# A change to a kernel

A Trainium2 kernel in raw Bass. Each change is traced through the code before it is run; then its result is given, and at the end why.

## The inputs

From the reference program:

~~~python
kernel_name = 'mk_conv_seq_d4_conv_nchw512_r2_d8dd5d'
~~~

The reference program's inputs, by name, type and shape:

~~~text
x: float32 [16, 256, 32, 32]
L0_conv_Wq: float32 [128, 256]
L0_conv_bq: float32 [128]
L0_conv_Wk: float32 [128, 256]
L0_conv_bk: float32 [128]
L0_conv_Wv: float32 [128, 256]
L0_conv_bv: float32 [128]
L0_conv_Wr: float32 [256, 128]
L0_conv_br: float32 [256]
L0_conv_gamma: float32 [256]
L0_conv_beta: float32 [256]
L0_conv_running_mean: float32 [256]
L0_conv_running_var: float32 [256]
L1_conv_gn_scale: float32 [256]
L1_conv_gn_bias: float32 [256]
L1_conv_w_qkv: float32 [768, 256]
L1_conv_b_qkv: float32 [768]
L1_conv_w_proj: float32 [256, 256]
L1_conv_b_proj: float32 [256]
L2_conv_norm1_w: float32 [256]
L2_conv_norm1_b: float32 [256]
L2_conv_kv_w: float32 [512, 256]
L2_conv_kv_b: float32 [512]
L2_conv_norm2_w: float32 [256]
L2_conv_norm2_b: float32 [256]
L2_conv_out_w: float32 [256, 256]
L2_conv_out_b: float32 [256]
L3_conv_bias: float32 [256]
L3_conv_up_filter: float32 [12]
L3_conv_down_filter: float32 [12]
~~~

## The kernel

This version passes the check below. Parts that the changes do not touch are left out, as marked.

~~~python
from contextlib import ExitStack
import concourse.bass as bass
from concourse import mybir
ALU = mybir.AluOpType
ACT = mybir.ActivationFunctionType
AX_X = mybir.AxisListType.X
F32 = mybir.dt.float32
F32R = mybir.dt.float32r
B, C, H, W = 16, 256, 32, 32
P = 128
CT = C // P
N = H * W
HALF = N // 2
NT = N // P
CR = C // 2
Q4 = 4
HEADS, DH = 8, 32
GROUPS4 = HEADS // Q4
UNITS = GROUPS4 * 2
STACK = 3 * DH
# ... lines 21 to 24 left out
REACH = 3
# ... lines 26 to 28 left out
VEC = {}
for _name, _n in (("bq", 1), ("bk", 1), ("bv", 1), ("br", CT), ("gamma", CT), ("beta", CT), ("mean", CT), ("var", CT),
                  ("gn1_scale", CT), ("gn1_bias", CT), ("b_qk", 2 * GROUPS4), ("b_proj", CT),
                  ("gn2_scale", CT), ("gn2_bias", CT), ("gn3_scale", CT), ("gn3_bias", CT)):
    VEC[_name] = (sum(n for _, n in VEC.values()), _n)
# ... lines 34 to 45 stand in the diff
    48: ["up0", "up1"], 49: ["up2", "up3"], 50: ["up4", "up5"], 51: ["up6", "up7"],
    52: ["dn00"], 53: ["dn01"], 54: ["dn02"], 55: ["dn03"],
# ... lines 48 to 50 left out
OF_B, OF_J = ("q1", "k1", "v1"), ("l0", "corr", "soft", "av", "wr", "stats1", "norm1", "q0", "k0", "v0")
FIRST = [name for names in SIDE.values() for name in names if name.startswith(OF_J)]
def beside(n, i, j):
    for name in SIDE.get(n, ()):
        if name == "copy_x" or name.startswith(OF_B) or (i is not None and not name.startswith(OF_J)) \
                or (j is not None and name.startswith(OF_J)):
            yield name
START = 1
class Signal:
    def __init__(self, sem, per_image, size=1):
        self.sem, self.per_image, self.size = sem, per_image, size
    def __call__(self, image, k):
        image, away = image if isinstance(image, tuple) else (image, 0)
        return image * (self.per_image * self.size) + ((away * self.per_image + k) * self.size + START)
def number(image):
    return image[0] + image[1] if isinstance(image, tuple) else image
def chain_kernel(nc, x, weights, vectors, rows, filters, consts, out):
    with ExitStack() as ctx:
        def sb(name, shape, dt=F32, over=None):
            return (over or ctx).enter_context(nc.sbuf_tensor(name, shape, dt))
        looped = []
        def signal(name, per_image, size=1):
            made = Signal(ctx.enter_context(nc.semaphore(name)), per_image, size)
            if per_image:
                looped.append(made)
            return made
        ps = ctx.enter_context(nc.psum_tensor("ps", [P, 8, HALF], F32))
        wq0 = sb("wq0", [P, CT, 3 * CR])
# ... lines 79 to 102 left out
        gve = sb("gve", [P, 3, CT])
        rstd = sb("rstd", [P, 3, CT])
# ... lines 105 to 124 stand in the diff
            hi1 = sb("hi1", [P, 2, N], F32R, over=own)
            lo1 = sb("lo1", [P, 2, N], F32R, over=own)
# ... lines 127 to 157 left out
        def v(name, i=0):
            at = VEC[name][0]
            return vec[:, at + i:at + i + 1]
        def vv(name):
            at, n = VEC[name]
            return vec[:, at:at + n]
        def both(at=6):
# ... lines 165 to 169 left out
        prep_p = signal("prep_p", 0)
# ... lines 171 to 175 left out
        corr0 = signal("corr0", 1)
# ... lines 177 to 181 left out
        av0 = signal("av0", 1)
# ... lines 183 to 193 left out
        lo1_ok = signal("lo1_ok", 8)
        stack_ok = [signal(f"stack_ok{g}", 6 * Q4, 16) for g in range(GROUPS4)]
        v1_mm = signal("v1_mm", 2)
# ... lines 197 to 214 stand in the diff
        xn2_ok = signal("xn2_ok", 2)
        ones2 = signal("ones2", 1)
# ... lines 217 to 243 left out
        o3_ok = signal("o3_ok", 2)
        stored = signal("stored", 2, 16)
# ... lines 246 to 256 stand in the diff
            with eng.Fori(1, B - 1) as b:
                period((b, 0), (b, -1), (b, 1))
            period(B - 1, B - 2, None)
            last(B - 1)
        def copied(eng, n, *images):
            if n % 4 or not isinstance(images[0], tuple):
                return images
            register = eng.alloc_register(f"image_at_step{n}")
# ... lines 265 to 272 stand in the diff
        @block.sync
        def _(sp):
            for made in looped:
                sp.sem_inc(made.sem, START)
            for dst, src in loads:
                sp.dma_start(dst[:, 0:WIN] if dst is dn_h else dst[tuple(slice(None) for _ in dst.shape)], src).then_inc(consts_in.sem, 16)
            def load(j):
                for ct in range(CT):
                    sp.dma_start(xb[:, ct, :], x[number(j), ct * P:(ct + 1) * P, :]).then_inc(x_in.sem, 16)
            def copy_x(b, i, j):
                if i is not None:
                    sp.wait_ge(xn2_ok.sem, xn2_ok(i, 2))
                sp.dma_start(xa[:, :, :], xb[:, :, :]).then_inc(xa_in.sem, 16)
                if j is not None:
                    sp.wait_ge(xa_in.sem, xa_in(b, 1))
                    load(j)
            def stack(b, before, g, part):
                sp.wait_ge(hi1_ok.sem, hi1_ok(b, 2 * (2 * g + part + 1)))
                sp.wait_ge(lo1_ok.sem, lo1_ok(b, 2 * (2 * g + part + 1)))
                if before is not None:
                    sp.wait_ge(s_mm.sem, s_mm(before, STEPS * Q4 // 2 * (g + 1)))
                for h in range(Q4):
                    for r, of in enumerate(((hi1, lo1, hi1), (hi1, hi1, lo1))[part]):
                        at = slice(DH * r, DH * r + DH)
                        src = of[DH * h:DH * h + DH, part, :]
                        if part:
                            sp.dma_start(ks[at, g * Q4 + h, :].bitcast(F32), src.bitcast(F32))\
                              .then_inc(stack_ok[g].sem, 16)
                        else:
                            sp.dma_start(qs[at, 2 * g:2 * g + 2, h, :].bitcast(F32),
# ... lines 303 to 309 stand in the diff
                sp.wait_ge(o3_ok.sem, o3_ok(i, ct + 1))
                sp.dma_start(out[number(i), ct * P:(ct + 1) * P, :], o3[:, ct, :]).then_inc(stored.sem, 16)
            def side(name, b, i, j):
                if name == "copy_x":
                    copy_x(b, i, j)
                elif name in ("q1", "k1"):
                    stack(b, i, 1, int(name == "k1"))
                elif name in ("q0", "k0"):
                    stack(j, b, 0, int(name == "k0"))
                elif name in ("dn03", "dn13"):
                    store(i, int(name[2]))
# ... lines 321 to 333 left out
            def last(i):
                for names in SIDE.values():
                    for name in names:
                        if not name.startswith(OF_B + OF_J) and name != "copy_x":
                            side(name, None, i, None)
            periods(sp, first, period, last)
            sp.wait_ge(stored.sem, stored(B, 0))
        @block.gpsimd
        def _(pool):
            pool.memset(minus_half[:, :], -0.5).then_inc(prep_p.sem, 1)
            pool.wait_ge(prep_p.sem, 1)
            pool.memset(ks[STACK:STACK + 1, :, :].bitcast(F32), 1.0).then_inc(prep_p.sem, 1)
# ... lines 346 to 368 stand in the diff
                        if not name.startswith(OF_B + OF_J):
                            side(name, None, i, None)
            periods(pool, first, period, last)
        @block.vector
        def _(dve):
            dve.wait_ge(consts_in.sem, 16 * len(loads))
            dve.wait_ge(prep_p.sem, PREP_P)
            done = 0
            def prepared(ins):
                nonlocal done
                done += 1
                ins.then_inc(prep_v.sem, 1)
# ... lines 381 to 384 left out
            for r in range(WIN):
                ins = dve.tensor_scalar(dn_m[:, r * W:(r + 1) * W], dn_w[:, :], dn_h[:, r:r + 1], None, ALU.mult)
# ... lines 387 to 392 left out
            dve.wait_ge(prep_v.sem, done)
            prepared(dve.tensor_tensor(add0[:, :], add0[:, :], inv0[:, :], ALU.mult))
            dve.wait_ge(prep_v.sem, done)
            dve.tensor_tensor(add0[:, :], add0[:, :], vv("beta"), ALU.add).then_inc(prep_v.sem, 1)
            assert done + 1 == PREP_V + 1, done
            dve.wait_ge(prep_v.sem, done + 1)
# ... lines 399 to 406 left out
            def stats(n, i, src, ct):
                step, last = stepper(n, i, ct)
                for half in range(2):
                    ins = dve.bn_stats(st6[:, n, ct, half, :], src[:, ct, half * HALF:(half + 1) * HALF])
# ... lines 411 to 415 left out
                for ct in range(CT):
                    ins = dve.bn_aggr(mv[:, n, ct, :], st6[:, n, ct, :, :])
# ... lines 418 to 444 left out
            def turn(j, m):
                dst, pattern = ((qT0, "p (h w) -> p h w"), (kT0, "p (h w) -> p h w"), (vT0, "p (h w) -> p w h"))[m]
                dve.wait_ge(l0_sb.sem, l0_sb(j, m + 1))
                dve.transpose(dst[:, :, :], slots0[:, m % 2, :].rearrange(pattern, h=H)).then_inc(tr0.sem, 1)
# ... lines 449 to 456 left out
            def weights0(j):
# ... lines 458 to 461 left out
                dve.reciprocal(sum0[:, :], sum0[:, :]).then_inc(sum0_ok.sem, 1)
            def result0(j):
                dve.wait_ge(sum0_ok.sem, sum0_ok(j, 2))
                dve.wait_ge(av0.sem, av0(j, 1))
                dve.tensor_tensor(y0, ps[:, 6:8, :].rearrange("p a (c n) -> p (a c) n", n=32),
                                  sum0[:, :].unsqueeze(2).to_broadcast([P, 32, 32]), ALU.mult).then_inc(y0_ok.sem, 1)
# ... lines 468 to 470 left out
            def residual0(j, ct):
                dve.wait_ge(wr_mm.sem, wr_mm(j, ct + 1))
                dve.scalar_tensor_tensor(out=xb[:, ct, :], in0=both(), scalar=inv0[:, ct:ct + 1], in1=xb[:, ct, :],
                                         op0=ALU.mult, op1=ALU.add).then_inc(res0.sem, 1)
                dve.wait_ge(res0.sem, res0(j, ct + 1))
                dve.tensor_scalar(xb[:, ct, :], xb[:, ct, :], add0[:, ct:ct + 1], None, ALU.add).then_inc(x1_ok.sem, 1)
            def low(b, g, part):
                k = 2 * g + part
                for hf in range(2):
                    at = slice(hf * HALF, (hf + 1) * HALF)
                    dve.wait_ge(hi1_ok.sem, hi1_ok(b, 2 * k + hf + 1))
                    dve.scalar_tensor_tensor(out=lo1[:, part, at], in0=ps[:, 6 + hf, :], scalar=v("b_qk", k),
                                             in1=hi1[:, part, at].bitcast(F32), op0=ALU.add, op1=ALU.subtract)\
                        .then_inc(lo1_ok.sem, 1)
            def values_in(b, g):
                dve.wait_ge(v1_mm.sem, v1_mm(b, g + 1))
                for m in range(2):
                    dve.tensor_tensor(vo[:, 4 * m:4 * m + 4, g * Q4:(g + 1) * Q4, 0:DH],
                                      ps[:, 6 + m, :].rearrange("p (s h d) -> p s h d", s=4, d=DH),
                                      rowc[:, g * P:(g + 1) * P].rearrange("p (s h d) -> p s h d", s=1, d=DH)
                                      .to_broadcast([P, 4, Q4, DH]), ALU.add).then_inc(v1_ok.sem, 1)
            def max_steps(b, m, pair):
                k = 4 * (2 * (m % 2) + pair) + m % NT // 2
# ... lines 494 to 532 stand in the diff
                dve.scalar_tensor_tensor(out=xa[:, ct, :], in0=both(), scalar=v("b_proj", ct), in1=xa[:, ct, :],
                                         op0=ALU.add, op1=ALU.add).then_inc(x2_ok.sem, 1)
            def kv_in(i, m):
                if m == 0:
                    dve.memset(v2[:, :, C:C + 1], 1.0).then_inc(ones2.sem, 1)
                for t in (2 * m, 2 * m + 1):
                    dve.wait_ge(kv_mm.sem, kv_mm(i, t + 1))
                    dve.tensor_tensor(k2[:, t, :], ps[:, 6 + t % 2, 0:C], rowc[:, C:2 * C], ALU.add).then_inc(kv_ok.sem, 1)
                    dve.tensor_tensor(v2[:, t, 0:C], ps[:, 6 + t % 2, C:2 * C], rowc[:, 2 * C:3 * C],
                                      ALU.add).then_inc(kv_ok.sem, 1)
            def k_maxima(i, b, m):
# ... lines 544 to 547 left out
                dve.tensor_reduce(cmx[:, m * P:(m + 1) * P], k2[:, :, m * P:(m + 1) * P].rearrange("p t d -> p d t"),
                                  AX_X, ALU.max).then_inc(cmx_ok.sem, 1)
            def q_maxima(m):
                at = slice(4 * m, 4 * m + 4)
                dve.tensor_reduce(rmx[:, at], k2[:, at, :], AX_X, ALU.max, negate=True).then_inc(rmx_ok.sem, 1)
# ... lines 553 to 559 left out
            def k_less_max(i, m):
                at = slice(4 * m, 4 * m + 4)
                dve.wait_ge(cmb_ok.sem, cmb_ok(i, 1))
                dve.wait_ge(qe_ok.sem, qe_ok(i, 4 * m + 4))
                dve.tensor_tensor(k2[:, at, :], k2[:, at, :], cmx[:, :].unsqueeze(1).to_broadcast([P, 4, C]),
                                  ALU.subtract).then_inc(ksub.sem, 1)
# ... lines 566 to 591 left out
            def side(name, b, i, j):
# ... lines 593 to 664 left out
            def first():
                for name in FIRST:
                    side(name, None, None, 0)
                for m in range(NT):
                    max_steps(0, m, 0)
# ... lines 670 to 676 stand in the diff
            def period(b, i, j):
# ... lines 678 to 686 stand in the diff
                        if m < STEPS:
# ... lines 688 to 702 stand in the diff
                    for name in names:
                        if not name.startswith(OF_B + OF_J):
                            side(name, None, i, None)
            periods(dve, first, period, last)
        @block.scalar
        def _(act):
            act.wait_ge(consts_in.sem, 16 * len(loads))
            act.wait_ge(prep_v.sem, PREP_V + 1)
            def exponentials(b, i, n, pair):
                for h in (2 * pair, 2 * pair + 1):
                    k = Q4 * n + h
                    if h == 0:
                        if n > 0:
# ... lines 716 to 734 stand in the diff
                    act.wait_ge(stack_ok[1].sem, stack_ok[1](b, 6 * Q4))
                if m == 2:
                    act.wait_ge(tr0.sem, tr0(j, 1))
                act.activation(slots0[:, m % 2, :], both(), ACT.Identity, bias=v(("bq", "bk", "bv")[m]))\
                    .then_inc(l0_sb.sem, 1)
            def high(b, g, part):
                k = 2 * g + part
                for hf in range(2):
# ... lines 743 to 745 left out
                    act.activation(hi1[:, part, hf * HALF:(hf + 1) * HALF], ps[:, 6 + hf, :], ACT.Identity,
                                   bias=v("b_qk", k)).then_inc(hi1_ok.sem, 1)
            def side(name, b, i, j):
                digit = int(name[-1]) if name[-1].isdigit() else None
                if name in ("l0q", "l0k", "l0v"):
                    qkv0(j, b, "qkv".index(name[2]))
                elif name == "soft1":
                    act.wait_ge(sub0.sem, sub0(j, 1))
                    act.activation(e0, e0, ACT.Exp).then_inc(exp0.sem, 1)
                elif name in ("q0", "k0"):
                    high(j, 0, int(name == "k0"))
                elif name in ("q1", "k1"):
                    high(b, 1, int(name == "k1"))
                elif name in ("qe0", "qe1"):
                    act.wait_ge(rmx_ok.sem, rmx_ok(i, digit + 1))
                    for t in range(4 * digit, 4 * digit + 4):
                        act.activation(qe[:, t, :], k2[:, t, :], ACT.Exp, bias=rmx[:, t:t + 1],
                                       accum_out=qsum[:, t:t + 1]).then_inc(qe_ok.sem, 1)
                elif name in ("kexp0", "kexp1"):
                    at = slice(4 * digit, 4 * digit + 4)
                    act.wait_ge(ksub.sem, ksub(i, digit + 1))
                    act.activation(k2[:, at, :], k2[:, at, :], ACT.Exp).then_inc(ke_ok.sem, 1)
                elif name in ("o20", "o21"):
                    act.wait_ge(o2_mm.sem, o2_mm(i, digit + 1))
                    act.activation(o2[:, digit, :], both(), ACT.Copy).then_inc(o2_ok.sem, 1)
                elif name == "gelu":
                    act.wait_ge(gn_v[2].sem, gn_v[2](i, 12))
                    for ct in range(CT):
                        act.activation(o2[:, ct, :], o2[:, ct, :], ACT.Gelu, bias=gb[:, 2, ct:ct + 1],
                                       scale=ga[:, 2, ct:ct + 1]).then_inc(g2_ok.sem, 1)
                elif name.startswith("up"):
                    f = int(name[2:])
                    act.wait_ge(up_mm.sem, up_mm(i, f + 1))
                    act.activation(up3[:, 4 * (f % 8):4 * (f % 8) + 4, :].rearrange("p s c -> p (s c)"),
                                   ps[:, 6 + f % 2, :], ACT.Relu, scale=(1.0 - SLOPE) * ROOT2).then_inc(relu_ok.sem, 1)
                elif name in ("dn03", "dn13"):
                    ct = int(name[2])
                    act.wait_ge(dn_mm.sem, dn_mm(i, ct + 1))
                    act.activation(o3[:, ct, :], both(), ACT.Copy).then_inc(o3_ok.sem, 1)
# ... lines 785 to 811 stand in the diff
                            side(name, None, i, None)
            periods(act, first, period, last)
        @block.tensor
        def _(pe):
            pe.wait_ge(consts_in.sem, 16 * len(loads))
            pe.wait_ge(prep_p.sem, PREP_P)
            pe.wait_ge(prep_v.sem, PREP_V + 1)
            def product(dst, pairs):
                for n, (lhsT, rhs) in enumerate(pairs):
                    ins = pe.matmul(dst, lhsT, rhs, start=(n == 0), stop=(n == len(pairs) - 1))
                return ins
            def both_halves(weights, src, signal):
                for hf in range(2):
                    ins = product(ps[:, 6 + hf, :], [(w, s[:, hf * HALF:(hf + 1) * HALF]) for w, s in zip(weights, src)])
                ins.then_inc(signal.sem, 1)
# ... lines 827 to 831 left out
            def logits(b, n, pair, i):
                u, s = n // NT, n % NT
                for h in (2 * pair, 2 * pair + 1):
                    k = Q4 * n + h
                    if k >= 2:
                        pe.wait_ge(p_ok.sem, p_ok(b, k - 1))
                    elif i is not None:
                        pe.wait_ge(p_ok.sem, p_ok(i, STEPS * Q4 + k - 1))
                    if s == 0 and h == 0:
                        pe.wait_ge(row_in.sem, row_in(b, u + 1))
                    pe.matmul(ps[:, k % 2, :], ks[0:STACK + 1, (u // 2) * Q4 + h, s * P:(s + 1) * P],
                              qs[0:STACK + 1, u, h, :], start=True, stop=True).then_inc(s_mm.sem, 1)
            def max_products(b, m, pair, i=None):
                u, s = m // NT, m % NT
                if m in (0, STEPS // 2) and pair == 0:
                    pe.wait_ge(stack_ok[u // 2].sem, stack_ok[u // 2](b, 6 * Q4))
# ... lines 848 to 884 stand in the diff
                ins.then_inc(av_mm.sem, 1)
            def qkv0(b, i, j, m):
                if m == 0:
# ... lines 888 to 890 left out
                    elif b is not None:
                        pe.wait_ge(v1_ok.sem, v1_ok(b, 4))
# ... lines 893 to 897 left out
            def scores0(i, j, q):
# ... lines 899 to 902 left out
                for c in range(8 * q, 8 * q + 8):
                    for r in range(Q4):
                        at = slice(32 * r, 32 * r + 32)
                        ins = pe.matmul(ps[at, 6 + c // 16, 32 * (c % 16):32 * (c % 16) + 32],
                                        qT0[at, :, c], kT0[at, :, c], start=True, stop=True)
                if q == Q4 - 1:
                    ins.then_inc(corr0.sem, 1)
            def values0(i, j, q):
# ... lines 911 to 916 left out
                for c in range(8 * q, 8 * q + 8):
                    for r in range(Q4):
                        at = slice(32 * r, 32 * r + 32)
                        ins = pe.matmul(ps[at, 6 + c // 16, 32 * (c % 16):32 * (c % 16) + 32],
                                        pT0[at, c, :], vT0[at, :, c], start=True, stop=True)
                if q == Q4 - 1:
                    ins.then_inc(av0.sem, 1)
# ... lines 924 to 931 left out
            def qk1(b, i, g, part):
# ... lines 933 to 937 left out
                elif part == 0:
                    pe.wait_ge(v1_ok.sem, v1_ok(b, 2))
                    if i is not None:
                        pe.wait_ge(o3_ok.sem, o3_ok(i, 0))
                for hf in range(2):
                    if part == 1:
                        pe.wait_ge(lo1_ok.sem, lo1_ok(b, 2 * (k - 1) + hf + 1))
                    if part == 1 and hf == 1 and g == 0 and i is not None:
                        pe.wait_ge(gn_v[2].sem, gn_v[2](i, 6))
# ... lines 947 to 954 stand in the diff
                    ins = product(ps[:, 6 + t // 4, (t % 4) * P:(t % 4 + 1) * P],
                                  [(xn1[:, kt, t * P:(t + 1) * P], wv1[:, kt, g * P:(g + 1) * P]) for kt in range(CT)])
                ins.then_inc(v1_mm.sem, 1)
# ... lines 958 to 964 stand in the diff
                else:
                    pe.wait_ge(x2_ok.sem, x2_ok(i, 1))
                both_halves([wp1[:, kt, ct * P:(ct + 1) * P] for kt in range(CT)], channel_tiles(att1), proj_mm)
# ... lines 968 to 975 left out
            def maxima_turned(i):
                pe.wait_ge(cmx_ok.sem, cmx_ok(i, CT))
                for ct in range(CT):
                    ins = pe.transpose(ps[:, 6, ct * P:(ct + 1) * P], cmx[:, ct * P:(ct + 1) * P], ident[:, :])
                ins.then_inc(cmt_mm.sem, 1)
            def maxima_spread(i):
                pe.wait_ge(cmc_ok.sem, cmc_ok(i, 1))
                for ct in range(CT):
                    ins = pe.matmul(ps[:, 7, ct * P:(ct + 1) * P], cmc[:, ct:ct + 1].to_broadcast([P, P]),
                                    ident[:, :], start=True, stop=True)
                ins.then_inc(cmb_mm.sem, 1)
# ... lines 987 to 993 left out
            def q_turned(i, j, m):
# ... lines 995 to 1000 left out
                for hf in range(2):
                    if m == 1:
                        pe.wait_ge(qc_ok.sem, qc_ok(i, 1 + hf))
                    for t in range(4):
                        ins = pe.transpose(ps[:, 6 + hf, t * P:(t + 1) * P], qe[:, 4 * hf + t, m * P:(m + 1) * P],
# ... lines 1006 to 1015 left out
            def z_product(i, j, m):
# ... lines 1017 to 1022 left out
                for s in range(2):
                    at = slice((2 * m + s) * P, (2 * m + s + 1) * P)
# ... lines 1025 to 1027 left out
                    for kt in range(CT):
                        ins = pe.matmul(ps[:, 6 + m % 2, s * C + kt * P:s * C + (kt + 1) * P], xn2[:, kt, at],
                                        ident[:, :], start=False, stop=True, skip_group_check=True)
                ins.then_inc(z_mm.sem, 1)
            def up(i, f):
# ... lines 1033 to 1039 left out
                for m in range(4):
# ... lines 1041 to 1043 left out
                    ins = product(ps[:, 6 + f % 2, m * P:(m + 1) * P],
                                  [(up_m[:, k, :], z3[:, s, ct * P:(ct + 1) * P]) for s, k in tiles])
                ins.then_inc(up_mm.sem, 1)
            def down(i, ct, part):
                if part == 0:
                    pe.wait_ge(up_ok.sem, up_ok(i, 8 * ct + 8))
                for t in range(8 * part, 8 * part + 8):
                    lo, hi = max(t - REACH, 0), min(t + REACH + 1, H)
                    for bank in range(2):
# ... lines 1053 to 1055 left out
                        at = (r - (t - REACH)) * W
                        ins = pe.matmul(ps[:, 6 + bank, (r - 16 * bank) * W:(e - 16 * bank) * W],
# ... lines 1058 to 1060 left out
                if part == 3:
                    ins.then_inc(dn_mm.sem, 1)
            def side(name, b, i, j):
# ... lines 1064 to 1078 left out
                elif name in ("q1", "k1"):
                    qk1(b, i, 1, int(name == "k1"))
                elif name == "v0":
                    v1(j, i, 0)
                elif name == "v1":
                    v1(b, i, 1)
# ... lines 1085 to 1092 stand in the diff
                        pe.wait_ge(lo1_ok.sem, lo1_ok(j, 2))
                    average(2, i, avg16)
                elif name.startswith("kv"):
                    kv(i, digit)
                elif name == "kmaxT":
                    maxima_turned(i)
                elif name == "spread":
                    maxima_spread(i)
                elif name in ("context0", "context1"):
# ... lines 1102 to 1112 left out
            def first():
                for name in FIRST:
                    side(name, None, None, 0)
                for m in range(NT):
# ... lines 1117 to 1123 stand in the diff
            def period(b, i, j):
                for n in range(STEPS):
                    b, i, j = copied(pe, n, b, i, j)
# ... lines 1127 to 1134 stand in the diff
                        elif j is not None:
                            max_products(j, m - STEPS, pair, b)
                        if pair == 0 and (n or i is not None):
                            of, before = (b, n - 1) if n else (i, STEPS - 1)
# ... lines 1139 to 1148 stand in the diff
                            side(name, None, i, None)
            periods(pe, first, period, last)
def kernel(x, **w):
    import numpy as np
    import concourse.bacc as bacc
    from concourse.bass_utils import run_bass_kernel_spmd
    def tiles(a):
        a = np.asarray(a)
        return np.ascontiguousarray(a.reshape(-1, P, a.shape[-1]).transpose(1, 0, 2))
# ... lines 1158 to 1163 left out
    arrays = {"x": np.ascontiguousarray(x.reshape(B, C, N))}
# ... lines 1165 to 1182 left out
    lane = np.arange(P)
    h4, w4 = lane // W, lane % W
    r, d, e = (i.reshape(-1) for i in np.meshgrid(np.arange(4), np.arange(-1, 2), np.arange(2), indexing="ij"))
    up = a[L3 + "up_filter"]
    arrays["up_h"] = toeplitz(up, 2 * (4 * d[None] + h4[:, None]) - (2 * r + e)[None] + 6)
    arrays["up_w"] = toeplitz(up, 2 * w4[:, None] - np.arange(UPH)[None] + 6)
    down = a[L3 + "down_filter"]
    e2, w2 = lane // UPH, lane % UPH
# ... lines 1191 to 1204 stand in the diff
    chain_kernel(nc, ap["x"], ap, ap["vectors"], ap["rows"], ap, ap, out)
    got = run_bass_kernel_spmd(nc, [{"in_" + k: t for k, t in arrays.items()}], core_ids=[0])
    return got.results[0]["out"].reshape(B, C, H, W)
~~~

## The check

Each version is built for the chip and then run in the instruction-level simulator with its race detector on. The run must end, and the outputs must be finite and agree with the reference within bounds. A version can fail by a data race, a semaphore race, a deadlock, NaN or inf, wrong values, a read of memory that it has not written, or a refusal by the build. The simulator fills memory that was never written with NaN and refuses most reads of bytes that still belong to an earlier tile.

## Change 1, to the kernel above

~~~diff
--- before.py
+++ after.py
@@ -34,12 +34,13 @@
 NVEC = sum(n for _, n in VEC.values())
 LEAD = 2
 STEPS = UNITS * NT
+ADDS = UNITS * 2 * (NT - 1)
 SIDE = {
-    0: ["q1"], 1: ["k1"], 3: ["proj0"], 4: ["proj1"], 5: ["stats2a"], 6: ["stats2b", "v1"], 7: ["norm2a"],
-    8: ["norm2b", "copy_x"], 9: ["kv0"], 10: ["kv1"], 11: ["kv2"], 12: ["kv3"], 13: ["kmax0"], 14: ["kmax1"],
-    15: ["kmaxT", "rmax0"], 16: ["spread", "rmax1"], 17: ["l0q", "qe0"], 18: ["l0k", "qe1"], 19: ["l0v", "ksub0"],
-    20: ["corr0", "kexp0", "ksub1"], 21: ["corr1", "kexp1"], 22: ["corr2", "corr3", "qn"], 23: ["soft0"],
-    24: ["soft1"], 25: ["context0"], 26: ["soft2", "context1"], 27: ["av0"], 28: ["av1"], 29: ["av2", "av3"],
+    0: ["q1"], 1: ["k1"], 3: ["v1"], 5: ["proj0"], 6: ["proj1"], 7: ["stats2a"], 8: ["stats2b"], 9: ["norm2a"],
+    10: ["norm2b", "copy_x"], 11: ["kv0"], 12: ["kv1"], 13: ["kv2"], 14: ["kv3"], 15: ["kmax0"], 16: ["kmax1"],
+    17: ["kmaxT", "rmax0"], 18: ["spread", "rmax1"], 19: ["l0q", "qe0"], 20: ["l0k", "qe1"], 21: ["l0v", "ksub0"],
+    22: ["corr0", "corr1", "kexp0", "ksub1"], 23: ["corr2", "corr3", "kexp1"], 24: ["qn", "soft0"], 25: ["soft1"],
+    26: ["context0"], 27: ["soft2", "context1"], 28: ["av0", "av1"], 29: ["av2", "av3"],
     31: ["qT0"], 32: ["qT1"], 33: ["wr0"], 34: ["wr1"], 35: ["o20", "stats1a"], 36: ["o21", "stats1b"],
     37: ["norm1a", "stats3a"], 38: ["norm1b", "stats3b"], 39: ["q0"], 40: ["norm3a", "k0"], 41: ["norm3b"],
     42: ["v0", "gelu"], 44: ["z0"], 45: ["z1"], 46: ["z2"], 47: ["z3"],
@@ -105,20 +106,17 @@
         ga = sb("ga", [P, 3, CT])
         gma = sb("gma", [P, 3, CT])
         gb = sb("gb", [P, 3, CT])
-        pick = sb("pick", [8 * Q4, 4, P])
+        ones = sb("ones", [P, DH])
         spare = sb("spare", [P, 1])
         xn1 = sb("xn1", [P, CT, N])
         ks = sb("ks", [P, HEADS, N], F32R)
         qs = sb("qs", [P, UNITS, Q4, HALF], F32R)
         vo = sb("vo", [P, NT, HEADS, DH])
         mxh = sb("mxh", [P, 4 * Q4, 2])
-        sumh = sb("sumh", [P, 2, 4 * Q4, 2])
-        apart = sb("apart", [P, 4 * Q4, 2])
-        rsum = sb("rsum", [P, 4 * Q4])
         stat = sb("stat", [P, 2, 4 * Q4])
         mrow = sb("mrow", [4 * Q4, P], F32R)
-        srow = sb("srow", [8 * Q4, P])
         prob = sb("prob", [P, 2, Q4, HALF])
+        total = sb("total", [P, Q4, HALF])
         recs = sb("recs", [P, HALF])
         att1 = sb("att1", [P, GROUPS4, N])
         with ExitStack() as own:
@@ -197,18 +195,17 @@
         v1_ok = signal("v1_ok", 4)
         max_mm = signal("max_mm", STEPS * Q4)
         max_ok = signal("max_ok", STEPS * Q4)
-        sum_ok = signal("sum_ok", STEPS * Q4)
-        join_v = signal("join_v", UNITS * 2)
-        apart_ok = signal("apart_ok", UNITS)
-        rec_ok = signal("rec_ok", UNITS * 3)
+        join_v = signal("join_v", UNITS)
+        total_ok = signal("total_ok", ADDS)
+        sum_mm = signal("sum_mm", UNITS)
+        raw_ok = signal("raw_ok", UNITS)
+        rec_ok = signal("rec_ok", UNITS)
         row_mm = signal("row_mm", UNITS)
-        row_ok = signal("row_ok", UNITS * 2)
+        row_ok = signal("row_ok", UNITS)
         row_in = signal("row_in", UNITS, 16)
         s_mm = signal("s_mm", STEPS * Q4)
         p_ok = signal("p_ok", STEPS * Q4)
         av_mm = signal("av_mm", STEPS)
-        spread_mm = signal("spread_mm", UNITS)
-        spread_ok = signal("spread_ok", UNITS)
         att_ok = signal("att_ok", UNITS)
         proj_mm = signal("proj_mm", 2)
         x2_ok = signal("x2_ok", 2)
@@ -246,11 +243,11 @@
         loads = [(wq0, weights["wq0"]), (wr0, weights["wr0"]), (wqk1, weights["wqk1"]), (wv1, weights["wv1"]),
                  (wp1, weights["wp1"]), (wkv2, weights["wkv2"]), (wo2, weights["wo2"]), (vec, vectors),
                  (rowc, rows), (ident, consts["ident"]), (avg8, consts["avg8"]), (avg16, consts["avg16"]),
-                 (pick, consts["pick"]),
                  (up_h, filters["up_h"]), (up_w, filters["up_w"]), (dn_h, filters["dn_h"]), (dn_w, filters["dn_w"])]
         PREP_V = 27
-        PREP_P = 5
-        MAX_BANKS = (2, 3, 5)
+        PREP_P = 6
+        MAX_BANKS = (2, 3)
+        ROW_BANK = 5
         def periods(eng, first, period, last):
             first()
             period(0, None, 1)
@@ -265,8 +262,8 @@
             eng.reg_mov(register, images[0][0])
             copy = eng.snap(register, min_val=1, max_val=B - 2)
             return [(copy, away) for _, away in images]
-        def spread_bank(t):
-            return MAX_BANKS[(Q4 * NT * ((t + 1) % UNITS) + 2) % 3]
+        def added(n, pair):
+            return (n // NT) * 2 * (NT - 1) + 2 * (n % NT - 1) + pair + 1
         def turn_at(n):
             return (n - 1) // NT + 1 if n % NT == NT - LEAD else None
         block = ctx.enter_context(nc.Block())
@@ -303,7 +300,7 @@
                                          src.bitcast(F32).rearrange("p (a n) -> p a n", a=2))\
                               .then_inc(stack_ok[g].sem, 16)
             def rows_in(b, u):
-                sp.wait_ge(row_ok.sem, row_ok(b, 2 * u + 1))
+                sp.wait_ge(row_ok.sem, row_ok(b, u + 1))
                 sp.dma_start(qs[STACK:STACK + 1, u % UNITS, :, :].bitcast(F32), mrow[:, :].bitcast(F32))\
                     .then_inc(row_in.sem, 16)
             def store(i, ct):
@@ -346,23 +343,33 @@
             pool.wait_ge(prep_p.sem, 2)
             pool.memset(stat[:, :, :], 1.0).then_inc(prep_p.sem, 1)
             pool.wait_ge(prep_p.sem, 3)
+            pool.memset(ones[:, :], 1.0).then_inc(prep_p.sem, 1)
+            pool.wait_ge(prep_p.sem, 4)
             pool.wait_ge(consts_in.sem, 16 * len(loads))
             pool.tensor_scalar(inv0[:, :], vv("var"), EPS, None, ALU.add).then_inc(prep_p.sem, 1)
-            pool.wait_ge(prep_p.sem, 4)
+            pool.wait_ge(prep_p.sem, 5)
             pool.tensor_tensor(inv0[:, :], inv0[:, :], minus_half[:, :], ALU.pow).then_inc(prep_p.sem, 1)
             def side(name, b, i, j):
                 if name in ("norm1a", "norm2a", "norm3a"):
                     n = int(name[4]) - 1
                     pool.wait_ge(gn_v[n].sem, gn_v[n](j if n == 0 else i, 9))
                     pool.tensor_tensor(rstd[:, n, :], gve[:, n, :], minus_half[:, :], ALU.pow).then_inc(gn_p[n].sem, 1)
+            def add(b, n, pair):
+                s, at = n % NT, slice(2 * pair, 2 * pair + 2)
+                pool.wait_ge(p_ok.sem, p_ok(b, Q4 * n + 2 * pair + 2))
+                pool.tensor_tensor(total[:, at, :], prob[:, 0, at, :] if s == 1 else total[:, at, :],
+                                   prob[:, n % 2, at, :], ALU.add).then_inc(total_ok.sem, 1)
             def first():
                 for name in FIRST:
                     side(name, None, None, 0)
             def period(b, i, j):
                 for n in range(STEPS):
                     b, i, j = copied(pool, n, b, i, j)
-                    for name in [*beside(2 * n, i, j), *beside(2 * n + 1, i, j)]:
-                        side(name, b, i, j)
+                    for pair in range(2):
+                        if n % NT:
+                            add(b, n, pair)
+                        for name in beside(2 * n + pair, i, j):
+                            side(name, b, i, j)
             def last(i):
                 for names in SIDE.values():
                     for name in names:
@@ -494,39 +501,24 @@
                 for e in range(2):
                     at = Q4 * m + 2 * pair + e
                     dve.wait_ge(max_mm.sem, max_mm(b, at + 1))
-                    dve.tensor_reduce(mxh[:, k, e:e + 1], ps[:, MAX_BANKS[at % 3], :], AX_X, ALU.max,
+                    dve.tensor_reduce(mxh[:, k, e:e + 1], ps[:, MAX_BANKS[at % 2], :], AX_X, ALU.max,
                                       negate=True).then_inc(max_ok.sem, 1)
             def maxima_joined(b, t):
                 dve.wait_ge(max_ok.sem, max_ok(b, Q4 * NT * (t + 1)))
                 dve.wait_ge(row_mm.sem, row_mm(b, t))
                 dve.tensor_tensor(stat[:, 0, :].bitcast(F32R), mxh[:, :, 0], mxh[:, :, 1], ALU.min).then_inc(join_v.sem, 1)
-                dve.wait_ge(join_v.sem, join_v(b, 2 * t + 1))
-                dve.tensor_tensor(apart[:, :, :], stat[:, 0, :].unsqueeze(2).to_broadcast([P, 4 * Q4, 2]), mxh[:, :, :],
-                                  ALU.subtract).then_inc(join_v.sem, 1)
-                dve.wait_ge(join_v.sem, join_v(b, 2 * t + 2))
-            def sums_joined(b, t):
-                dve.wait_ge(row_mm.sem, row_mm(b, t + 1))
-                dve.wait_ge(apart_ok.sem, apart_ok(b, t + 1))
-                dve.tensor_tensor(apart[:, :, :], apart[:, :, :], sumh[:, t % 2, :, :], ALU.mult).then_inc(rec_ok.sem, 1)
-                dve.wait_ge(rec_ok.sem, rec_ok(b, 3 * t + 1))
-                dve.tensor_tensor(rsum[:, :], apart[:, :, 0], apart[:, :, 1], ALU.add).then_inc(rec_ok.sem, 1)
-                dve.wait_ge(rec_ok.sem, rec_ok(b, 3 * t + 2))
-                dve.reciprocal(stat[:, 1, :], rsum[:, :]).then_inc(rec_ok.sem, 1)
             def rows_turned(b, t):
                 dve.wait_ge(row_mm.sem, row_mm(b, t + 1))
                 dve.wait_ge(row_in.sem, row_in(b, t))
-                dve.tensor_copy(mrow[:, :], ps[0:4 * Q4, spread_bank(t), 0:P]).then_inc(row_ok.sem, 1)
-                dve.tensor_copy(srow[:, :], ps[0:8 * Q4, spread_bank(t), 0:P]).then_inc(row_ok.sem, 1)
-            def reciprocals_in(b, u):
-                dve.wait_ge(spread_mm.sem, spread_mm(b, u + 1))
-                dve.wait_ge(att_ok.sem, att_ok(b, u))
-                dve.tensor_copy(recs[:, :], ps[:, spread_bank(u + 1), :]).then_inc(spread_ok.sem, 1)
+                dve.tensor_copy(mrow[:, :], ps[0:4 * Q4, ROW_BANK, 0:P]).then_inc(row_ok.sem, 1)
             def normalise(b, u):
                 g, th = u // 2, u % 2
-                dve.wait_ge(av_mm.sem, av_mm(b, (u + 1) * NT))
-                dve.wait_ge(spread_ok.sem, spread_ok(b, u + 1))
-                dve.tensor_tensor(att1[:, g, th * HALF:(th + 1) * HALF], ps[:, 4, :], recs[:, :],
-                                  ALU.mult).then_inc(att_ok.sem, 1)
+                at = slice(th * HALF, (th + 1) * HALF)
+                dve.wait_ge(sum_mm.sem, sum_mm(b, u + 1))
+                dve.reciprocal(recs[:, :], ps[:, ROW_BANK, :]).then_inc(rec_ok.sem, 1)
+                dve.wait_ge(rec_ok.sem, rec_ok(b, u + 1))
+                dve.wait_ge(raw_ok.sem, raw_ok(b, u + 1))
+                dve.tensor_tensor(att1[:, g, at], att1[:, g, at], recs[:, :], ALU.mult).then_inc(att_ok.sem, 1)
             def residual1(i, ct):
                 dve.wait_ge(proj_mm.sem, proj_mm(i, ct + 1))
                 dve.wait_ge(xa_in.sem, xa_in(i, 1))
@@ -670,7 +662,6 @@
                     max_steps(0, m, 1)
                 maxima_joined(0, 0)
                 rows_turned(0, 0)
-                sums_joined(0, 0)
                 for m in range(NT, NT + LEAD):
                     max_steps(0, m, 0)
                     max_steps(0, m, 1)
@@ -678,9 +669,8 @@
                 for n in range(STEPS):
                     b, i, j = copied(dve, n, b, i, j)
                     t = turn_at(n)
-                    if t is not None:
-                        if t < UNITS or j is not None:
-                            maxima_joined(b, t)
+                    if t is not None and (t < UNITS or j is not None):
+                        maxima_joined(b, t)
                         rows_turned(b, t)
                     for pair in range(2):
                         m = n + NT + LEAD
@@ -688,15 +678,12 @@
                             max_steps(b, m, pair)
                         elif j is not None:
                             max_steps(j, m - STEPS, pair)
-                        if pair == 1 and t is not None and (t < UNITS or j is not None):
-                            sums_joined(b, t)
-                        of, u = (b, n // NT - 1) if n else (i, UNITS - 1)
-                        if n % NT == 0 and pair == 0 and of is not None:
-                            normalise(of, u)
+                        if n % NT == 1 and pair == 0:
+                            of, u = (b, n // NT - 1) if n > 1 else (i, UNITS - 1)
+                            if of is not None:
+                                normalise(of, u)
                         for name in beside(2 * n + pair, i, j):
                             side(name, b, i, j)
-                        if pair == 0 and t is not None:
-                            reciprocals_in(b, t - 1)
             def last(i):
                 normalise(i, UNITS - 1)
                 for names in SIDE.values():
@@ -716,19 +703,18 @@
                             act.wait_ge(av_mm.sem, av_mm(b, n - 1))
                         elif i is not None:
                             act.wait_ge(av_mm.sem, av_mm(i, STEPS - 1))
+                    if h == 2 * pair:
+                        done = n - 1 if n % NT == 2 else n - 2
+                        if done >= 0:
+                            act.wait_ge(total_ok.sem, total_ok(b, added(done, pair)))
+                        elif i is not None:
+                            act.wait_ge(total_ok.sem, total_ok(i, added(STEPS + done, pair)))
                     act.wait_ge(s_mm.sem, s_mm(b, k + 1))
                     act.activation(prob[:, n % 2, h, :], ps[:, k % 2, :], ACT.Exp).then_inc(p_ok.sem, 1)
-            def sums(b, m, pair):
-                k = 4 * (2 * (m % 2) + pair) + m % NT // 2
-                for e in range(2):
-                    at = Q4 * m + 2 * pair + e
-                    bank = MAX_BANKS[at % 3]
-                    act.wait_ge(max_ok.sem, max_ok(b, at + 1))
-                    act.activation(ps[:, bank, :], ps[:, bank, :], ACT.Exp, bias=mxh[:, k, e:e + 1],
-                                   accum_out=sumh[:, m // NT % 2, k, e:e + 1]).then_inc(sum_ok.sem, 1)
-            def halves(b, t):
-                act.wait_ge(join_v.sem, join_v(b, 2 * t + 2))
-                act.activation(apart[:, :, :], apart[:, :, :], ACT.Exp).then_inc(apart_ok.sem, 1)
+            def unscaled(b, u):
+                g, th = u // 2, u % 2
+                act.wait_ge(av_mm.sem, av_mm(b, (u + 1) * NT))
+                act.activation(att1[:, g, th * HALF:(th + 1) * HALF], ps[:, 4, :], ACT.Copy).then_inc(raw_ok.sem, 1)
             def qkv0(j, b, m):
                 act.wait_ge(l0_mm.sem, l0_mm(j, m + 1))
                 if m == 0 and b is not None:
@@ -785,27 +771,18 @@
             def first():
                 for name in FIRST:
                     side(name, None, None, 0)
-                for m in range(NT + LEAD):
-                    sums(0, m, 0)
-                    sums(0, m, 1)
-                    if m == NT - 1:
-                        halves(0, 0)
             def period(b, i, j):
                 for n in range(STEPS):
                     b, i, j = copied(act, n, b, i, j)
                     for pair in range(2):
                         exponentials(b, i, n, pair)
-                        t = turn_at(n)
-                        if t is not None and pair == 0 and (t < UNITS or j is not None):
-                            halves(b, t)
-                        m = n + NT + LEAD
-                        if m < STEPS:
-                            sums(b, m, pair)
-                        elif j is not None:
-                            sums(j, m - STEPS, pair)
+                        of, u = (b, n // NT - 1) if n else (i, UNITS - 1)
+                        if n % NT == 0 and pair == 0 and of is not None:
+                            unscaled(of, u)
                         for name in beside(2 * n + pair, i, j):
                             side(name, b, i, j)
             def last(i):
+                unscaled(i, UNITS - 1)
                 for names in SIDE.values():
                     for name in names:
                         if not name.startswith(OF_B + OF_J):
@@ -848,37 +825,38 @@
                 head = 2 * (s % 2) + pair
                 for e in range(2):
                     k = Q4 * m + 2 * pair + e
-                    if k >= 3:
-                        pe.wait_ge(sum_ok.sem, sum_ok(b, k - 2))
+                    if k >= 2:
+                        pe.wait_ge(max_ok.sem, max_ok(b, k - 1))
                     elif i is not None:
-                        pe.wait_ge(sum_ok.sem, sum_ok(i, STEPS * Q4 - (1, 0, 2)[k]))
-                    if k % (Q4 * NT) == 2 and (u > 0 or i is not None):
-                        pe.wait_ge(spread_ok.sem, spread_ok(b, u - 1))
-                    pe.matmul(ps[:, MAX_BANKS[k % 3], :], qs[0:STACK, u, head, (s // 2) * P:(s // 2 + 1) * P],
+                        pe.wait_ge(max_ok.sem, max_ok(i, STEPS * Q4 + k - 1))
+                    pe.matmul(ps[:, MAX_BANKS[k % 2], :], qs[0:STACK, u, head, (s // 2) * P:(s // 2 + 1) * P],
                               ks[0:STACK, (u // 2) * Q4 + head, e * HALF:(e + 1) * HALF],
                               start=True, stop=True).then_inc(max_mm.sem, 1)
-            def turn(b, t, joined=True):
-                if joined:
-                    pe.wait_ge(sum_ok.sem, sum_ok(b, Q4 * NT * (t + 1)))
-                    pe.wait_ge(join_v.sem, join_v(b, 2 * t + 1))
-                else:
-                    pe.wait_ge(sum_ok.sem, sum_ok(b, Q4 * STEPS))
-                pe.wait_ge(rec_ok.sem, rec_ok(b, 3 * t))
-                pe.transpose(ps[0:8 * Q4, spread_bank(t), 0:P], stat[:, :, :].rearrange("p a k -> p (a k)"),
+            def turn(b, t, i=None):
+                pe.wait_ge(join_v.sem, join_v(b, t + 1))
+                if t >= 2:
+                    pe.wait_ge(rec_ok.sem, rec_ok(b, t - 1))
+                elif i is not None:
+                    pe.wait_ge(rec_ok.sem, rec_ok(i, UNITS + t - 1))
+                pe.transpose(ps[0:8 * Q4, ROW_BANK, 0:P], stat[:, :, :].rearrange("p a k -> p (a k)"),
                              ident[:, :]).then_inc(row_mm.sem, 1)
-            def spread(b, t):
-                pe.wait_ge(row_ok.sem, row_ok(b, 2 * t + 2))
-                for a in range(4):
-                    ins = pe.matmul(ps[:, spread_bank(t), a * P:(a + 1) * P], pick[:, a, :], srow[:, :],
+            def sums(b, u, j):
+                pe.wait_ge(total_ok.sem, total_ok(b, added(u * NT + NT - 1, 1)))
+                if u + 2 < UNITS:
+                    pe.wait_ge(row_ok.sem, row_ok(b, u + 3))
+                elif j is not None:
+                    pe.wait_ge(row_ok.sem, row_ok(j, u + 3 - UNITS))
+                for h in range(Q4):
+                    ins = pe.matmul(ps[DH * h:DH * h + DH, ROW_BANK, :], ones[:, :], total[:, h, :],
                                     start=True, stop=True)
-                ins.then_inc(spread_mm.sem, 1)
+                ins.then_inc(sum_mm.sem, 1)
             def values(b, n, i=None):
                 u, s = n // NT, n % NT
                 pe.wait_ge(p_ok.sem, p_ok(b, Q4 * n + Q4))
                 if s == 0 and n > 0:
-                    pe.wait_ge(att_ok.sem, att_ok(b, u))
+                    pe.wait_ge(raw_ok.sem, raw_ok(b, u))
                 elif n == 0 and i is not None:
-                    pe.wait_ge(att_ok.sem, att_ok(i, UNITS))
+                    pe.wait_ge(raw_ok.sem, raw_ok(i, UNITS))
                 for h in range(Q4):
                     ins = pe.matmul(ps[DH * h:DH * h + DH, 4, :], vo[:, s, (u // 2) * Q4 + h, :],
                                     prob[:, n % 2, h, :], start=(s == 0), stop=(s == NT - 1))
@@ -947,8 +925,6 @@
                     product(ps[:, 6 + hf, :], [(wqk1[:, kt, k * P:(k + 1) * P], xn1[:, kt, hf * HALF:(hf + 1) * HALF])
                                                for kt in range(CT)]).then_inc(qk1_mm.sem, 1)
             def v1(b, i, g):
-                if g == 1 and i is not None:
-                    pe.wait_ge(x2_ok.sem, x2_ok(i, 2))
                 for t in range(NT):
                     if t % 4 == 0:
                         pe.wait_ge(lo1_ok.sem, lo1_ok(b, 2 * (2 * g + 1) + t // 4 + 1))
@@ -958,7 +934,7 @@
             def proj(b, i, ct):
                 if ct == 0:
                     if b is not None:
-                        pe.wait_ge(lo1_ok.sem, lo1_ok(b, 8))
+                        pe.wait_ge(v1_ok.sem, v1_ok(b, 4))
                     else:
                         pe.wait_ge(o3_ok.sem, o3_ok(i, 0))
                     pe.wait_ge(att_ok.sem, att_ok(i, UNITS))
@@ -1085,8 +1061,7 @@
                 elif name in ("proj0", "proj1"):
                     proj(b, i, digit)
                 elif name == "norm2a":
-                    if b is not None:
-                        pe.wait_ge(v1_ok.sem, v1_ok(b, 4))
+                    pe.wait_ge(x2_ok.sem, x2_ok(i, 2))
                     average(1, i, avg16)
                 elif name == "norm3a":
                     if j is not None:
@@ -1117,7 +1092,6 @@
                     max_products(0, m, 0)
                     max_products(0, m, 1)
                 turn(0, 0)
-                pe.wait_ge(row_ok.sem, row_ok(0, 2))
                 for m in range(NT, NT + LEAD):
                     max_products(0, m, 0)
                     max_products(0, m, 1)
@@ -1127,8 +1101,10 @@
                     for pair in range(2):
                         logits(b, n, pair, i)
                         t = turn_at(n)
-                        if pair == 0 and t is not None:
-                            turn(b, t, t < UNITS or j is not None)
+                        if pair == 0 and t is not None and t < UNITS:
+                            turn(b, t, i)
+                        elif pair == 0 and t == UNITS and j is not None:
+                            turn(j, 0, b)
                         m = n + NT + LEAD
                         if m < STEPS:
                             max_products(b, m, pair)
@@ -1139,10 +1115,14 @@
                             values(of, before, i)
                         for name in beside(2 * n + pair, i, j):
                             side(name, b, i, j)
-                        if pair == 0 and t is not None:
-                            spread(b, t)
+                        if pair == 1 and n % NT == 0:
+                            if n:
+                                sums(b, n // NT - 1, j)
+                            elif i is not None:
+                                sums(i, UNITS - 1, b)
             def last(i):
                 values(i, STEPS - 1)
+                sums(i, UNITS - 1, None)
                 for names in SIDE.values():
                     for name in names:
                         if not name.startswith(OF_B + OF_J):
@@ -1191,14 +1171,10 @@
     arrays["dn_h"] = toeplitz(down, e2[:, None] - 2 * np.arange(WIN)[None] + 11)
     arrays["dn_w"] = toeplitz(down, w2[:, None] - 2 * np.arange(W)[None] + 5)
     arrays["ident"] = np.eye(P, dtype=np.float32)
-    arrays["pick"] = np.zeros((2, Q4, 4, 4, Q4, DH), np.float32)
-    for h in range(Q4):
-        for t in range(4):
-            arrays["pick"][1, h, t, t, h] = 1.0
-    arrays["pick"] = arrays["pick"].reshape(8 * Q4, 4, P)
     for name, size in (("avg8", 8), ("avg16", 16)):
         arrays[name] = np.kron(np.eye(P // size), np.full((size, size), 1.0 / size)).astype(np.float32)
-    nc = bacc.Bacc("TRN2", target_bir_lowering=False, num_devices=1)
+    nc = bacc.Bacc("TRN2", target_bir_lowering=False, num_devices=1,
+                   dynamic_dma_scratch_size=1024)
     ap = {k: nc.dram_tensor("in_" + k, t.shape, mybir.dt.from_np(t.dtype), kind="ExternalInput").ap()
           for k, t in arrays.items()}
     out = nc.dram_tensor("out", (B, C, N), F32, kind="ExternalOutput").ap()
~~~

### Trace

1. Hunks in order.
- SIDE is rescheduled; ADDS = 4·2·7 = 56.
- Buffers: `pick`, `sumh`, `apart`, `rsum` and `srow` go; `ones` [P,32] and `total` [P,4,512] come.
- Signals: `join_v`, `rec_ok` and `row_ok` shrink to UNITS per image. `total_ok`, `sum_mm` and `raw_ok` are new. `sum_ok`, `apart_ok`, `spread_mm` and `spread_ok` go.
- PREP_P becomes 6, MAX_BANKS (2, 3), ROW_BANK 5; `added` replaces `spread_bank`.
- SP: `rows_in` waits on `row_ok(b, u + 1)`.
- Pool: memset of `ones`; `add` accumulates `prob` into `total`.
- DVE: maxima use two banks; `rows_turned` makes one copy; `normalise` takes a reciprocal of bank 5 and scales `att1` in place.
- ACT: exponentials wait on `total_ok`; `unscaled` copies bank 4 to `att1`; `sums` and `halves` go.
- PE: `max_products` waits on `max_ok`; `turn` and `sums` share bank 5; `values` waits on `raw_ok`; `v1`, `proj` and `norm2a` waits move.
- Host: `pick` is removed and the DMA scratch is set to 1024.

2. Constants. HEADS 8, Q4 4, so GROUPS4 = 2 and UNITS = 4. NT = 8, STEPS = 32, LEAD = 2. Pool preparation increments: minus_half, ks, stat, ones, inv0 add, inv0 pow, six in all. That matches `PREP_P = 6`, and the inserted wait for 4 and then 5 fits the order.

3. Space: `total` adds 8192 bytes per partition and `ones` 128. `pick` returns 2048, `srow` 512, and `sumh`, `apart` and `rsum` return 256+128+64. The net growth is about 5.2 KB, while the scratch setting is cut to 1024. The full total cannot be formed because allocations are left out. No refusal is shown.

4. Maxima banks. Product k≥2 waits `max_ok(b, k - 1)`, so reduction k-2 is complete and bank k%2 is free. For k = 0 and 1 after image i, the counts are 127 and 128, the last uses of banks 2 and 3. This closes. The DVE reads maxima straight from PSUM, with a single PSUM input.

5. Can `total` be overwritten while PE reads it? `sums(b,0)` is in PE order at n = 8, pair 1. The first overwriting add is n = 9, which waits on `p_ok(b, 38)`. ACT gives that only after `s_mm` for step 9, issued on PE after `sums`. The Trainium skill's TensorE page states that matmuls complete in program order, so this is ordered.

6. Can `prob` be overwritten under an add? At n = 2 buffer 0 was read by add 1, and `done = n - 1` waits for it. At n = 3 buffer 1 was read by add 1, and done = 1. At n = 4 buffer 0 was read by add 2, and done = 2. `added(1,0)` = 1 and `added(7,1)` = 14, matching 14 adds per unit. At n = 8, done = 6 covers even buffer reads; at n = 9, done = 7. `added(8,pair)` is 14 - 2 + pair + 1 = 13 + pair, below 15, but n = 10 uses done = 9, so s = 0 is never used there as a needed add. The wait is harmless.

7. Adds following each other on Pool: add 3 pair 0 reads what add 2 pair 0 wrote to `total`, and `p_ok` for step 3 implies only add 1. No semaphore orders the pair. Each element stays on one partition, hence one Q7 core; the skill's GPSIMD page warns about partitions that a different core wrote, which is not this case. A detector complaint remains possible but is not established.

8. `row_ok` now. Apart from SP's `START`, the only increment is in `rows_turned`: `dve.tensor_copy(mrow[:, :], ...).then_inc(row_ok.sem, 1)`, one per turn. `rows_in` for unit u waits on `row_ok(b, u + 1)`, so count u+1 means that turn u was copied. With START = 1, image 0 reaches semaphore value 2 after turn 0.

9. When are the turns issued? `turn_at(n)` gives n = 6 → 1, n = 14 → 2, n = 22 → 3, n = 30 → 4 (image j's turn 0). `first()` issues turn 0. On PE, turn t sits at n = 8t - 2.

10. When are the sums issued? At pair 1 of n%8 == 0: `sums(b, n // NT - 1, j)`. At n = 8 it is `sums(0, 0, 1)`. There u + 2 = 2 < 4, so PE executes `pe.wait_ge(row_ok.sem, row_ok(b, u + 3))`, which is row_ok(0, 3) = value 4.

11. Can value 4 be reached? Turn 0 gives 2 and turn 1 (n = 6) gives 3. Value 4 needs `rows_turned(0, 2)`, which waits on `row_mm(b, 3)`, value 4. `row_mm` is raised by the transpose in `turn(0, 2)`, which stands on PE at n = 14, behind the blocked wait at n = 8. Apart from SP's `START`, no other instruction raises `row_mm` or `row_ok` in the printed lines. PE waits for a copy that waits for a later PE transpose: a cycle.

12. Is the off-by-one consistent elsewhere? For u = 2, n = 24, `row_ok(j, 1)` needs j's turn 0 at n = 30. For u = 3 the next period's n = 0 asks for row_ok(b, 2), turn 1 at n = 6. Every unit asks for one turn too many; only turn u+1 has been issued by then. The first instance is image 0, n = 8.

13. Is something blocked earlier? `normalise` starts at n = 9 and `unscaled` at n = 8 after `values(0, 7)`, which PE issues at n = 8 pair 0, before `sums`. The first period has i = None, so side work for i is absent. `q1` and `k1` at 0 and 1 precede `v1` at 3, whose `lo1_ok` wait of 7 is met by `k1`. Progress to n = 8 looks free.

14. Bank 5 before that point: turn 1 with i = None has no direct wait for the `mrow` copy of turn 0. However, `logits(0,0)` waits on `row_in`, whose DMA waits on `row_ok(0,1)`, and it precedes turn 1 on PE. This closes.

15. Legality: `sums` writes 32 partitions at 0, 32, 64 and 96, with fp32 stationary `ones` [128,32] and moving [128,512], one bank. Pool's add reads and writes SBUF only. The reciprocal reads PSUM and writes fp32 SBUF. All are legal.

16. Weighing: the cycle through `row_ok` is certain on every schedule and comes in the first image. The Pool read-after-write of step 7 is only a possible earlier report. The forecast is a hang, with PE held at the first `sums`.

Verdict before the run: it deadlocks (chance of passing: 2 in 100).

### Result

The version failed with a data race.

~~~text
RaceCondition: Single-core race (core 0)
READ(total) without proper synchronization with prior op WRITE(total) which is Pool instruction #15, but this READ is only synchronized with Pool instructions through #14.
Prior Instruction I-507 :  PL TensorTensor wait:S[p_ok]>=11 out=[dt.float32@total_set:[[2048, 128], [1, 1024]]] in=[dt.float32@total_set:[[2048, 128], [1, 1024]], dt.float32@prob_set:[[4096, 128], [1, 1024]]] op=AluOpType.add  update:S[total_ok]++1
Current Instruction I-511 :  PL TensorTensor wait:S[p_ok]>=15 out=[dt.float32@total_set:[[2048, 128], [1, 1024]]] in=[dt.float32@total_set:[[2048, 128], [1, 1024]], dt.float32@prob_set+2048:[[4096, 128], [1, 1024]]] op=AluOpType.add  update:S[total_ok]++1
~~~

## Trying a fix

Step 7 names this pair: I-507, `p_ok` >= 11, is `add` at n = 2, and I-511, `p_ok` >= 15, is n = 3, both pair 0 on `total`. A `total_ok` wait on the preceding add is required. Step 12's late `row_ok` count in `sums` needs mending too.

~~~diff
--- before.py
+++ after.py
@@ -358,4 +358,6 @@
                 s, at = n % NT, slice(2 * pair, 2 * pair + 2)
                 pool.wait_ge(p_ok.sem, p_ok(b, Q4 * n + 2 * pair + 2))
+                if s > 1:
+                    pool.wait_ge(total_ok.sem, total_ok(b, added(n - 1, pair)))
                 pool.tensor_tensor(total[:, at, :], prob[:, 0, at, :] if s == 1 else total[:, at, :],
                                    prob[:, n % 2, at, :], ALU.add).then_inc(total_ok.sem, 1)
@@ -843,8 +845,8 @@
             def sums(b, u, j):
                 pe.wait_ge(total_ok.sem, total_ok(b, added(u * NT + NT - 1, 1)))
-                if u + 2 < UNITS:
-                    pe.wait_ge(row_ok.sem, row_ok(b, u + 3))
+                if u + 1 < UNITS:
+                    pe.wait_ge(row_ok.sem, row_ok(b, u + 2))
                 elif j is not None:
-                    pe.wait_ge(row_ok.sem, row_ok(j, u + 3 - UNITS))
+                    pe.wait_ge(row_ok.sem, row_ok(j, u + 2 - UNITS))
                 for h in range(Q4):
                     ins = pe.matmul(ps[DH * h:DH * h + DH, ROW_BANK, :], ones[:, :], total[:, h, :],
~~~

For s > 1 each add waits for the previous step's add of its pair, an increment already issued on Pool, so no cycle arises. `sums` for u now waits for the copy of turn u + 1, issued two steps earlier, which also protects bank 5. For u = 3 this is turn 0 of the next image. What remains is a hidden fault in the rescheduled side work, whose waits are partly left out; a pass is likelier. Chance of passing: 77 in 100.

The patched version passed the check.

The pass confirms that the two edits together satisfy the check; it was not run on a chip. The new `total_ok` wait supplies the missing completion order and cures the reported race. At s = 2 that wait adds no order: ACT has already waited for the add at s = 1 of the same pair before it raises the `p_ok` count that this add needs. From s = 3 on an add gives up overlap with the previous step's add of its own pair. The `row_ok` edit removes the cycle traced in the code, but no run tested either hunk alone, and none showed the hang.

## Why change 1 failed

The rule that decides the case is the message's: a Pool read needs synchronization with the prior Pool write, and program order is not enough. Before the change Pool kept no running sum; ACT's `accum_out` filled `sumh`.

Whether a chip is harmed stays open: each core rereads its own 16 partitions, and the stale reads measured on the Trainium skill's GPSIMD page concern partitions that a different core wrote.

The trace in hindsight. Step 7 found the exact pair and its missing order, then let it go: "A detector complaint remains possible but is not established." It took one core per partition as sufficient, although the check runs a race detector and the new `add` has no wait on `total_ok`. Pool's preparation code puts `pool.wait_ge(prep_p.sem, 5)` between two dependent operations on `inv0`, also on the same partitions. Step 16 then ranked the hang first, though the add at n = 3 of image 0 comes before n = 8.

The hang of steps 10 to 12 is sound by the printed code: at n = 8 `sums` asks for `row_ok` value 4, while the two turns issued give 3. No run showed it. The patched version does not have it, since it asks for `row_ok(b, u + 2)`, value 3 at u = 0 of image 0, and for the next image's first turn at the last unit.

To carry over. When a change adds a running accumulation on Pool, look for semaphore order from the completion of the add that wrote the accumulator to each read of it, by a direct wait or by a chain through another engine, such as the one through ACT and `p_ok` that orders the add at n = 2. Treat the absence of both, with no explicit drain between, as a failure of the race check even when every core keeps to its own partitions. Rank it by the first step it touches against any later hang.
